# A change to a kernel

A Trainium2 kernel in raw Bass. Each change is traced through the code before it is run; then its result is given, and at the end why.

## The inputs

From the reference program:

~~~python
kernel_name = 'mk_flamingo_gated_d1_seqx_r4_eba8a0'
~~~

The reference program's inputs, by name, type and shape:

~~~text
x: float32 [2, 1024, 256]
ctx_1024: float32 [2, 77, 256]
g_xattn: float32 [1]
g_ffn: float32 [1]
L0_xattn_Wq: float32 [256, 256]
L0_xattn_bq: float32 [256]
L0_xattn_Wk: float32 [256, 256]
L0_xattn_bk: float32 [256]
L0_xattn_Wv: float32 [256, 256]
L0_xattn_bv: float32 [256]
L0_xattn_Wo: float32 [256, 256]
L0_xattn_bo: float32 [256]
L0_ffn_router_w: float32 [256, 8]
L0_ffn_w_in: float32 [8, 256, 256]
L0_ffn_b_in: float32 [8, 256]
L0_ffn_w_out: float32 [8, 256, 256]
L0_ffn_b_out: float32 [8, 256]
~~~

## The kernel

This version passes the check below. Parts that the changes do not touch are left out, as marked.

~~~python
from contextlib import ExitStack
import numpy as np
import concourse.bass as bass
from concourse import mybir
F32 = mybir.dt.float32
F32R = mybir.dt.float32r
F16 = mybir.dt.float16
I32 = mybir.dt.int32
U32 = mybir.dt.uint32
ALU = mybir.AluOpType
ACT = mybir.ActivationFunctionType
AX_X = mybir.AxisListType.X
P = 128
BATCH, SEQ, D = 2, 1024, 256
KV, NH, DH = 77, 16, 16
E, TOPK = 8, 2
TOK = BATCH * SEQ
TILES = TOK // P
BLK = 4
BLOCKS = TILES // BLK
BN = BLK * P
HH = NH // 2
HALF = HH * KV
CH = 5
CS = HALF // CH
CLEN = [CS] * (CH - 1) + [HALF - CS * (CH - 1)]
CHEADS = [(CS * k // KV, (CS * k + CLEN[k] - 1) // KV + 1) for k in range(CH)]
MROW = 32
VW = DH + 1
HT = TILES // BATCH
PAIRS = SEQ * TOPK
NT = (PAIRS - E) // P + E
ALL = BATCH * NT
Q = TOPK * HT
PACK = 8
WORDS = -(-NT // PACK)
XRING = 8
YRING = 4
EPS = 1e-5
AFTER = {
    "project": 1, "z2T_2": 3, "logits_2": 4, "z2T_3": 6, "logits_3": 7, "ranks": 12,
    "slot_list": 17,
    "exp": 8,
    "norm2_2": 1, "residual": 2, "stats2": 3, "take_2": 4, "norm2_3": 5, "softmax_start": 7,
    "softmax_end": 8, "choose_0": 9, "choose_1": 10, "count": 12, "place": 13, "hot_tiles": 14,
    "hot_0": 14, "hot_1": 15, "experts": 16, "list": 17,
    "inv_std": 1,
}
def constants():
    p = np.arange(P)
    parts = {
        "ident": np.eye(P),
        "tri": (p[:, None] < p[None, :]),
        "mask_k": (p[:, None] // DH == np.arange(HH)[None, :]),
        "mask_v": np.stack([(CS * k + p)[:, None] // KV == np.arange(HH) for k in range(CH)], 1),
        "iota_p": np.broadcast_to(p, (P, P)),
        "iota_t": np.broadcast_to(np.arange(NT), (P, NT)),
        "iota_e8": np.broadcast_to(np.arange(E) - E, (P, E)),
        "not_first": np.broadcast_to(np.arange(E * HT) % HT != 0, (P, E * HT)),
        "ones_e": np.ones((P, E)),
        "bits": np.broadcast_to(float(E) ** (np.arange(WORDS * PACK) % PACK), (P, WORDS * PACK)),
        "tok1": p[:, None] + P * np.arange(HT)[None, :] + 1,
        "idle": PAIRS + 1 + p[:, None] + P * np.arange(NT)[None, :],
        "ones_a": np.broadcast_to(((p == 0) | (p == 32))[:, None], (P, P)),
        "ones_b": np.broadcast_to(((p == 64) | (p == 96))[:, None], (P, P)),
        "sel": p[:, None] % MROW == np.arange(HALF) // KV,
    }
    place, cols, at = {}, [], 0
    for name, a in parts.items():
        a = np.asarray(a, np.float32).reshape(P, -1)
        place[name] = (at, at + a.shape[1])
        at += a.shape[1]
        cols.append(a)
    return np.ascontiguousarray(np.concatenate(cols, 1)), place
def build(nc, a, place):
    ctx = ExitStack()
    with ctx:
        early, late = ExitStack(), ExitStack()
        def sb(name, shape, dt, st=ctx):
            return st.enter_context(nc.sbuf_tensor(name, shape, dt))
        def sem(name):
            return ctx.enter_context(nc.semaphore(name))
        n_small = place["sel"][0]
        x_sb = sb("x_sb", [P, TILES, D], F32)
        cst = sb("cst", [P, n_small], F32)
        gates_in = sb("gates_in", [P, 2], F32)
        tg = sb("tg", [P, 2], F32)
        w_hi = [sb(f"w{n}_hi", [P, E * 2 * D], F32R) for n in ("in", "out")]
        w_lo = [sb(f"w{n}_lo", [P, E * 2 * D], F32R) for n in ("in", "out")]
        btab = sb("btab", [P, E * D], F32R)
        ones_a = sb("ones_a", [P, P], F32R)
        ones_b = sb("ones_b", [P, P], F32R)
        tri16 = sb("tri16", [P, 2, P], F16)
        lg = sb("lg", [P, TILES, E], F32)
        zT_hi = sb("zT_hi", [P, 2, BN], F32R)
        zT_lo = sb("zT_lo", [P, 2, BN], F32R)
        c_sb = sb("c_sb", [P, BLK, D], F32)
        wo_hi = sb("wo_hi", [P, 2, D], F32R)
        wo_lo = sb("wo_lo", [P, 2, D], F32R)
        obias = sb("obias", [P, D], F32R)
        stage = sb("stage", [P, 2, 2 * D], F32)
        bcol = sb("bcol", [P, 6], F32)
        brow = sb("brow", [1, D], F32)
# ... lines 104 to 130 left out
        prob = sb("prob", [P, 2 * CH * BN], F32, early)
        at = [0]
        def setup_view(n):
            at[0] += n
            return prob[:, at[0] - n:at[0]]
        ctxT = setup_view(2 * 2 * KV).rearrange("p (k n) -> p k n", k=2)
        ctx_rep = setup_view(2 * 2 * HALF).rearrange("p (k b n) -> p k b n", k=2, b=2)
# ... lines 138 to 141 left out
        def mo(name, shape, dt):
            return sb(name, shape, dt, late)
        pr = mo("pr", [P, HT, E], F32)
        tmp = mo("tmp", [P, HT, E], F32)
# ... lines 146 to 173 left out
        xg = mo("xg", [P, XRING, D], F32)
        xT_hi = mo("xT_hi", [P, 2, D], F32R)
        xT_lo = mo("xT_lo", [P, 2, D], F32R)
        h_sb = mo("h_sb", [P, 2, D], F32)
        hT_hi = mo("hT_hi", [P, 2, D], F32R)
        hT_lo = mo("hT_lo", [P, 2, D], F32R)
        y_sb = mo("y_sb", [P, YRING, D], F32)
        yc = [mo(f"yc{k}", [P, TILES, D], F32) for k in range(TOPK)]
        late.close()
        def pair(name):
            return ctx.enter_context(nc.psum_tensor(name, [P, 2, 512], F32))
        pG = pair("pG")
        pM = pair("pM")
        pS = pair("pS")
        pV = pair("pV")
        pL = [pM, pM, pG, pG]
        pR = [pM, pG]
        z_dram = [nc.dram_tensor(f"z_dram{n}", [SEQ, D], F32, kind="Internal").ap() for n in range(BATCH)]
        y_dram = [nc.dram_tensor(f"y_dram{n}", [PAIRS + NT * P, D], F32, kind="Internal").ap()
# ... lines 193 to 199 left out
        s_xg = [sem(f"s_xg{r}") for r in range(XRING)]
        s_ys = [sem(f"s_ys{r}") for r in range(YRING)]
        s_yc = [sem(f"s_yc{t}") for t in range(TILES // 2)]
        s_out = sem("s_out")
# ... lines 204 to 214 left out
        s_ps, exp_done, pv_ps, normed = sem("s_ps"), sem("exp_done"), sem("pv_ps"), sem("normed")
# ... lines 216 to 219 left out
        hot_ready, tab_ps, ex_ready, idx_ready = sem("hot_ready"), sem("tab_ps"), sem("ex_ready"), sem("idx_ready")
        xT_ps, x_hi, x_lo = sem("xT_ps"), sem("x_hi"), sem("x_lo")
        h_ps, h_ready, hT_ps, h_hi, h_lo = sem("h_ps"), sem("h_ready"), sem("hT_ps"), sem("h_hi"), sem("h_lo")
        y_ps, y_ready, combined, out_ready = sem("y_ps"), sem("y_ready"), sem("combined"), sem("out_ready")
        def c(name):
            lo, hi = place[name]
            return cst[:, lo:hi]
        ident = c("ident")
        x_t = a["x"].rearrange("(b t p) d -> b p t d", p=P, t=BLK)
# ... lines 229 to 231 left out
        def unit(blk, half):
            return (2 * blk + half) % 3
        block = ctx.enter_context(nc.Block())
        @block.sync
        def _(sp):
            def two(w):
                return w.rearrange("(k p) n -> p k n", p=P)
            sp.dma_start(x_sb[:, 0:BLK, :], x_t[0]).then_inc(s_x[0], 16)
            sp.dma_start(ctxT, two(a["ctx_t"])).then_inc(s_ctx, 16)
# ... lines 241 to 271 left out
            for n in range(BATCH):
                for r in range(YRING):
                    sp.wait_ge(s_ys[r], 16 * len(range(r, (n + 1) * NT, YRING)))
                for u in range(n * HT // 2, (n + 1) * HT // 2):
                    for k in range(TOPK):
# ... lines 277 to 283 left out
        def _(pool):
            step = [0]
            def link(ins):
                step[0] += 1
                ins.then_inc(pool_step, 1)
                pool.wait_ge(pool_step, step[0])
            def inv_std(which, n, src, done):
                pool.wait_ge(src, n + 1)
                link(nc.gpsimd.tensor_scalar(veps[:, which, :], mv[:, which, :, 1], EPS, None, ALU.add))
                nc.gpsimd.tensor_tensor(rstd[:, which, :], veps[:, which, :], half[:],
                                        ALU.pow).then_inc(done, 1)
            def split_weights(u0, u1):
                for u in range(u0, u1):
                    e, which = u // 2, u % 2
                    sl = slice(e * 2 * D, (e + 1) * 2 * D)
                    pool.wait_ge(s_stage[u % 2], 16 * (u // 2 + 1))
                    link(nc.gpsimd.tensor_copy(w_hi[which][:, sl], stage[:, u % 2, :]))
                    nc.gpsimd.tensor_tensor(w_lo[which][:, sl], stage[:, u % 2, :],
                                            w_hi[which][:, sl].bitcast(F32),
                                            ALU.subtract).then_inc(stage_used, 1)
# ... lines 304 to 308 left out
            def key_blocks(b, part, dst, done):
                for h in range(2):
                    nc.gpsimd.tensor_tensor(
                        dst[:, b, h, :].rearrange("p (h n) -> p h n", n=KV),
                        part[:, h, b * KV:(b + 1) * KV].unsqueeze(1).broadcast_to([P, HH, KV]),
                        c("mask_k").unsqueeze(2).broadcast_to([P, HH, KV]), ALU.mult).then_inc(done, 1)
# ... lines 315 to 343 left out
            for g in range(2):
                pool.wait_ge(s_bst[g], 64)
                sl = slice(g * BLK * D, (g + 1) * BLK * D)
                src = z2_sb[:].rearrange("p e d -> p (e d)")
                link(nc.gpsimd.tensor_copy(btab[:, sl], src))
# ... lines 349 to 378 left out
            def scatter(j):
                r = j % YRING
                pool.wait_ge(y_ready, j + 1)
                pool.indirect_dma_start(
                    out=y_dram[j // NT], out_offset=bass.IndirectOffsetOnAxis(ap=dst_i[:, j:j + 1], axis=0),
                    in_=y_sb[:, r, :], in_offset=None,
                ).then_inc(s_ys[r], 16)
# ... lines 386 to 396 left out
        def _(act):
            act.wait_ge(s_ctx, 16)
            for k in range(2):
                for b in range(BATCH):
                    last = nc.scalar.activation(
                        ctx_rep[:, k, b, :].rearrange("p (h n) -> p h n", h=HH),
                        ctxT[:, k, b * KV:(b + 1) * KV].unsqueeze(1).broadcast_to([P, HH, KV]), ACT.Copy)
            last.then_inc(rep_ready, 1)
            act.wait_ge(s_wq, 16)
            nc.scalar.activation(wq_hi[:].rearrange("p k n -> p (k n)"), stage[:, 0, :], ACT.Copy).then_inc(wq_h, 1)
            def split_z(b):
                act.wait_ge(zT_ps, 2 * b + 2)
                if b >= 3:
                    act.wait_ge(o_ps, b - 2)
                for k in range(2):
                    nc.scalar.activation(zT_hi[:, k, :], pG[:, k, :], ACT.Copy).then_inc(z_hi, 1)
            def split_q(b, h):
                act.wait_ge(q_ps, 2 * b + h + 1)
                if 2 * b + h >= 3:
                    act.wait_ge(s_ps, CH * (2 * b + h - 2))
                nc.scalar.activation(qT_hi[:, unit(b, h), :], pG[:, h, :], ACT.Identity,
                                     bias=bcol[:, h:h + 1]).then_inc(q_hi, 1)
            def negate_max(b, h):
                act.wait_ge(mT_ps, b + 2 if b else h + 1)
                rows = slice(MROW * h, MROW * h + HH)
                src = pG if b == 0 and h == 0 else pM
                nc.scalar.activation(m_sb[rows, h, :], src[rows, 0, :], ACT.Copy, scale=-1.0).then_inc(m_ready, 1)
            def exp(b, s):
                h, k = s // CH, s % CH
                n = 2 * CH * b + s
                act.wait_ge(s_ps, n + 1)
                if b >= 1 and k == 0:
                    act.wait_ge(pv_ps, BLK * (2 * (b - 1) + h + 1))
                nc.scalar.activation(prob[0:CLEN[k], s * BN:(s + 1) * BN], pS[0:CLEN[k], n % 2, :],
                                     ACT.Exp).then_inc(exp_done, 1)
            def split_c(b):
                act.wait_ge(cT_ps, b + 1)
                act.wait_ge(q_ps, min(2 * (b + 3), 2 * BLOCKS))
                nc.scalar.activation(zT_hi[:], pG[:], ACT.Copy).then_inc(c_hi, 1)
            def copy_z2(b):
                act.wait_ge(z2T_ps, b + 1)
                if b >= 1:
                    act.wait_ge(lg_ps, b)
                nc.scalar.activation(z2T[:], pL[b][:], ACT.Copy).then_inc(z2T_ready, 1)
                nc.scalar.dma_start(z_t[b // 2][b % 2], z2_sb[:]).then_inc(s_zd[b], 16)
            def router_exp(n):
                act.wait_ge(dif_ready, n + 1)
                nc.scalar.activation(tmp[:], pr[:], ACT.Exp).then_inc(e_ready, 1)
            def take_v(n):
                k = n % CH
                act.wait_ge(v_ps, n + 1)
                if n >= BLK:
                    act.wait_ge(v_ready, n - BLK + 1)
                width = 2 * (CHEADS[k][1] - CHEADS[k][0]) * DH
                nc.scalar.activation(c_sb[0:CLEN[k], n % BLK, 0:width], pV[0:CLEN[k], n % 2, 0:width],
                                     ACT.Copy).then_inc(v_raw, 1)
            act.wait_ge(s_bias, 16)
            for b in range(-1, BLOCKS):
                main = b >= 0
                nxt = b + 1 < BLOCKS
                prev = b >= 1
                for s in range(2 * CH):
                    if main:
                        if b == 0 and s == 0:
                            act.wait_ge(v_ps, BATCH * CH)
                            act.wait_ge(cst_ready, 1)
                        exp(b, s)
                    if s == 0 and nxt:
                        split_z(b + 1)
                    if s == 1 and b >= 2:
                        copy_z2(b - 2)
                    if s == 1 and b == -1:
                        for n in range(CH):
                            take_v(n)
                    if s == 2 and nxt:
                        split_q(b + 1, 0)
                    if s == 5 and nxt:
                        split_q(b + 1, 1)
                    if s == 5 and b == -1:
                        for n in range(CH, 2 * CH):
                            take_v(n)
                        act.wait_ge(s_sel, 16)
                        nc.scalar.activation(sel[:], sel_f, ACT.Copy).then_inc(cst_ready, 1)
                        act.wait_ge(m_zero, 2)
                        negate_max(0, 0)
                        nc.scalar.activation(tri16[:, 0, :], c("tri"), ACT.Copy)
                        nc.scalar.activation(ones_a[:], c("ones_a"), ACT.Copy)
                        nc.scalar.activation(ones_b[:], c("ones_b"), ACT.Copy).then_inc(ones_ready, 1)
                        act.wait_ge(s_wo, 16)
                        nc.scalar.activation(wo_hi[:].rearrange("p k n -> p (k n)"), stage[:, 1, :],
                                             ACT.Copy).then_inc(wo_h, 1)
                        act.wait_ge(s_brow, 32)
                        nc.scalar.activation(tg[:], gates_in[:], ACT.Tanh).then_inc(tg_ready, 1)
                    if s == 2 and b == BLOCKS - 1:
                        router_exp(0)
                    if s == (4 if b == BLOCKS - 1 else 6) and prev:
                        split_c(b - 1)
                    if b == 0 and s == 3:
                        negate_max(0, 1)
                if nxt and main:
                    negate_max(b + 1, 0)
                    negate_max(b + 1, 1)
            def x_high(j):
                act.wait_ge(xT_ps, j + 1)
                if j >= 2:
                    act.wait_ge(h_ps, j - 1)
                nc.scalar.activation(xT_hi[:, j % 2, :], pS[:, 0, 0:D], ACT.Copy).then_inc(x_hi, 1)
            def gelu(j):
                act.wait_ge(h_ps, j + 1)
                if j >= 2:
                    act.wait_ge(hT_ps, j - 1)
                nc.scalar.activation(h_sb[:, j % 2, :], pM[:, j % 2, 0:D],
                                     ACT.Gelu_apprx_tanh).then_inc(h_ready, 1)
            def h_high(j):
                act.wait_ge(hT_ps, j + 1)
                if j >= 2:
                    act.wait_ge(y_ps, j - 1)
                nc.scalar.activation(hT_hi[:, j % 2, :], pS[:, 1, 0:D], ACT.Copy).then_inc(h_hi, 1)
            def take_y(j):
                act.wait_ge(y_ps, j + 1)
                if j >= YRING:
                    act.wait_ge(s_ys[j % YRING], 16 * (j // YRING))
                nc.scalar.activation(y_sb[:, j % YRING, :], pV[:, j % 2, 0:D], ACT.Copy).then_inc(y_ready, 1)
            x_high(0)
            split_c(3)
            x_high(1)
            for j in range(ALL + 2):
                if j < ALL:
                    gelu(j)
                if 1 <= j <= ALL:
                    h_high(j - 1)
                if j >= 2:
                    take_y(j - 2)
                if j + 2 < ALL:
                    x_high(j + 2)
                if j == AFTER["z2T_2"]:
                    copy_z2(2)
                if j == AFTER["z2T_3"]:
                    copy_z2(3)
                if j == AFTER["exp"]:
                    router_exp(1)
        @block.vector
        def _(dve):
            step = [0]
            def link(ins):
                step[0] += 1
                ins.then_inc(dve_step, 1)
                dve.wait_ge(dve_step, step[0])
            def stats(which, src, done):
                for i in range(BLK):
                    last = nc.vector.bn_stats(st6[:, which, i, :], src[:, i, :])
                link(last)
                for i in range(BLK):
                    last = nc.vector.bn_aggr(mv[:, which, i, :], st6[:, which, i, :])
                last.then_inc(done, 1)
            def normalise(which, n, src, dst, inv, done):
                dve.wait_ge(inv, n + 1)
                for i in range(BLK):
                    last = nc.vector.tensor_scalar(dst[:, i, :], src[:, i, :], mv[:, which, i, 0:1],
                                                   rstd[:, which, i:i + 1], ALU.subtract, ALU.mult)
                last.then_inc(done, 1)
            def xs(b):
                return x_sb[:, b * BLK:(b + 1) * BLK, :]
            def norm1(b):
                if b >= 1:
                    dve.wait_ge(zT_ps, 2 * b)
                normalise(0, b, xs(b), z_sb, rstd1, z_ready)
            def split_z(b):
                for k in range(2):
                    dve.wait_ge(z_hi, 2 * b + k + 1)
                    nc.vector.tensor_tensor(zT_lo[:, k, :], pG[:, k, :], zT_hi[:, k, :].bitcast(F32),
                                            ALU.subtract).then_inc(z_lo, 1)
            def split_q(b, h):
                dve.wait_ge(q_hi, 2 * b + h + 1)
                u = unit(b, h)
                nc.vector.scalar_tensor_tensor(out=qT_lo[:, u, :], in0=pG[:, h, :], scalar=bcol[:, h:h + 1],
                                               in1=qT_hi[:, u, :].bitcast(F32), op0=ALU.add,
                                               op1=ALU.subtract).then_inc(q_lo, 1)
            def reduce_max(b, h, i):
                n = 8 * b + 4 * h + i
                if b >= 1 and n % 8 == 0:
                    dve.wait_ge(mT_ps, b + 1)
                if n == 0:
                    dve.wait_ge(m_zero, 3)
                for g in range(2):
                    dve.wait_ge(sm_ps, 2 * n + g + 1)
                    nc.vector.tensor_reduce(mx[:, i, MROW * h + 4 * g:MROW * h + 4 * g + 4],
                                            pM[:, g, 0:4 * KV].rearrange("p (h n) -> p h n", n=KV),
                                            AX_X, ALU.max).then_inc(sm_red, 1)
            def normalise_attention(b, h):
                n = 2 * b + h
                dve.wait_ge(pv_ps, BLK * (n + 1))
                v = pV[:].rearrange("p a (t w) -> p (a t) w", t=2)[:, :, 0:HH * VW].rearrange(
                    "p t (h w) -> p t h w", w=VW)
                link(nc.vector.reciprocal(rden[:], v[:, :, :, DH]))
                if b >= 1 and h == 0:
                    dve.wait_ge(cT_ps, b)
                if n == 0:
                    dve.wait_ge(v_ready, BATCH * CH)
                nc.vector.tensor_tensor(
                    c_sb[:, :, h * P:(h + 1) * P].rearrange("p t (h w) -> p t h w", w=DH),
                    v[:, :, :, 0:DH], rden[:].unsqueeze(3).broadcast_to([P, BLK, HH, DH]),
                    ALU.mult).then_inc(normed, 1)
            def split_c(b):
                dve.wait_ge(c_hi, b + 1)
                nc.vector.tensor_tensor(zT_lo[:], pG[:], zT_hi[:].bitcast(F32), ALU.subtract).then_inc(c_lo, 1)
            def residual(b):
                if b == 0:
                    dve.wait_ge(tg_ready, 1)
                dve.wait_ge(o_ps, b + 1)
                x4 = xs(b).rearrange("p (a t) d -> p a (t d)", a=2)
                nc.vector.scalar_tensor_tensor(out=x4, in0=pG[:], scalar=tg[:, 0:1], in1=x4,
                                               op0=ALU.mult, op1=ALU.add).then_inc(x1_ready, 1)
            def stats2(b):
                dve.wait_ge(x1_ready, b + 1)
                if b >= 1:
                    dve.wait_ge(rstd2, b)
                stats(1, xs(b), var2)
            def norm2(b):
                if b >= 1:
                    dve.wait_ge(s_zd[b - 1], 16)
                    dve.wait_ge(z2T_ps, b)
                else:
                    dve.wait_ge(bst_used, 2)
                normalise(1, b, xs(b), z2_sb, rstd2, z2_ready)
            def take_logits(b):
                dve.wait_ge(lg_ps, b + 1)
                nc.vector.tensor_copy(lg[:, b * BLK:(b + 1) * BLK, :].rearrange("p t e -> p (t e)"),
                                      pL[b][:, 0, 0:BLK * E]).then_inc(lg_ready, 1)
# ... lines 626 to 630 left out
            for h in range(2):
                dve.wait_ge(k_ps, h + 1)
                last = nc.vector.tensor_scalar(kT[:, h, :], pS[:, h, 0:2 * KV], bcol[:, 2 + h:3 + h],
                                               DH ** -0.5, ALU.add, ALU.mult)
            link(last)
# ... lines 636 to 664 left out
            def over_e(t):
                return t.unsqueeze(2).broadcast_to([P, HT, E])
            e8 = c("iota_e8").unsqueeze(1).broadcast_to([P, HT, E])
            def softmax_start(n):
                dve.wait_ge(lg_ready, 2 * (n + 1))
                logit = lg[:, n * HT:(n + 1) * HT, :]
                link(nc.vector.tensor_reduce(red1[:], logit, AX_X, ALU.max))
                nc.vector.tensor_tensor(pr[:], logit, over_e(red1[:]), ALU.subtract).then_inc(dif_ready, 1)
            def softmax_end(n):
                dve.wait_ge(e_ready, n + 1)
                link(nc.vector.tensor_reduce(red1[:], tmp[:], AX_X, ALU.add))
                link(nc.vector.reciprocal(red2[:], red1[:]))
                link(nc.vector.tensor_tensor(pr[:], tmp[:], over_e(red2[:]), ALU.mult))
            def choose(n, k):
                hot, top = (m1, m2)[k], ptop[:, k, n * HT:(n + 1) * HT]
                link(nc.vector.tensor_reduce(top, pr[:], AX_X, ALU.max))
                link(nc.vector.tensor_tensor(tmp[:], pr[:], over_e(top), ALU.is_equal))
                link(nc.vector.tensor_tensor(tmp[:], tmp[:], e8, ALU.mult))
                link(nc.vector.tensor_reduce(red1[:], tmp[:], AX_X, ALU.min))
                link(nc.vector.tensor_tensor(hot[:], e8, over_e(red1[:]), ALU.is_equal))
                if k == 0:
                    link(nc.vector.scalar_tensor_tensor(out=pr[:], in0=hot[:], scalar=-2.0, in1=pr[:],
                                                        op0=ALU.mult, op1=ALU.add))
                else:
                    nc.vector.tensor_tensor(m16[:], m1[:], m2[:], ALU.add).then_inc(m_done, 1)
            def count(n):
                dve.wait_ge(rank_ps, n + 1)
                link(nc.vector.tensor_copy(cnt[:], pR[n][:, 1, 0:HT * E].rearrange("p (t e) -> p e t", e=E)))
                link(nc.vector.tensor_tensor_scan(inc[:].rearrange("p e t -> p (e t)"), c("not_first"),
                                                  cnt[:].rearrange("p e t -> p (e t)"), 0.0, ALU.mult, ALU.add))
                nc.vector.tensor_tensor(base[:], inc[:], cnt[:], ALU.subtract)
                link(nc.vector.tensor_scalar(nt_i[:], inc[:, :, HT - 1], float(P - 1), None, ALU.add))
                link(nc.vector.tensor_scalar(nt_s[:], nt_i[:], 7, None, ALU.logical_shift_right))
                link(nc.vector.tensor_copy(nt[:], nt_s[:]))
                link(nc.vector.tensor_tensor_scan(ends[:], c("ones_e"), nt[:], 0.0, ALU.mult, ALU.add))
                link(nc.vector.tensor_tensor(starts[:], ends[:], nt[:], ALU.subtract))
# ... lines 701 to 714 left out
            def hot_tiles(n):
                link(nc.vector.tensor_tensor(hot_a[:], c("iota_t").unsqueeze(1).broadcast_to([P, Q, NT]),
                                             pa[:].unsqueeze(2).broadcast_to([P, Q, NT]), ALU.is_equal))
                for k in range(TOPK):
                    sl = slice(k * HT, (k + 1) * HT)
                    nc.vector.tensor_tensor(val_a[:, sl, :], hot_a[:, sl, :],
                                            c("tok1").unsqueeze(2).broadcast_to([P, HT, NT]), ALU.mult)
            def hot_places(n, k):
                sl = slice(k * HT, (k + 1) * HT)
                nc.vector.tensor_tensor(hot_b[:, sl, :], c("iota_p").unsqueeze(1).broadcast_to([P, HT, P]),
                                        pb[:, sl].unsqueeze(2).broadcast_to([P, HT, P]),
                                        ALU.is_equal).then_inc(hot_ready, 1)
            def experts(n):
                count = WORDS * PACK
                link(nc.vector.tensor_tensor(le[:], c("iota_p")[0:1, 0:count].unsqueeze(2).broadcast_to([1, count, E]),
                                             ends[0:1, :].unsqueeze(1).broadcast_to([1, count, E]), ALU.is_ge))
                link(nc.vector.tensor_reduce(ex_f[:], le[:], AX_X, ALU.add))
                link(nc.vector.scalar_tensor_tensor(out=ex_f[:], in0=ex_f[:], scalar=float(E - 1),
                                                    in1=c("bits")[0:1, :], op0=ALU.min, op1=ALU.mult))
                link(nc.vector.tensor_reduce(word[:], ex_f[:].rearrange("p (a b) -> p a b", b=PACK), AX_X,
                                             ALU.add))
                nc.vector.tensor_copy(ex_i[:, n * WORDS:(n + 1) * WORDS], word[:]).then_inc(ex_ready, 1)
            def list_slots(n):
                sl = slice(n * NT, (n + 1) * NT)
                dve.wait_ge(tab_ps, n + 1)
                link(nc.vector.tensor_copy(tab[:, 0:2, :].rearrange("p a n -> p (a n)"), pR[n][:, 0, 0:2 * NT]))
                nc.vector.tensor_scalar(tab[:, 3, :], tab[:, 1, :], 0.0, float(SEQ), ALU.is_gt, ALU.mult)
                link(nc.vector.tensor_tensor(tab[:, 2, :], tab[:, 0, :], tab[:, 1, :], ALU.add))
                nc.vector.tensor_scalar(src_i[:, sl], tab[:, 2, :], -1.0, 0.0, ALU.add, ALU.max)
                link(nc.vector.scalar_tensor_tensor(out=tab[:, 4, :], in0=tab[:, 2, :], scalar=0.0, in1=c("idle"),
                                                    op0=ALU.is_equal, op1=ALU.mult))
                link(nc.vector.tensor_tensor(tab[:, 3, :], tab[:, 3, :], tab[:, 4, :], ALU.add))
                nc.vector.scalar_tensor_tensor(out=dst_i[:, sl], in0=tab[:, 2, :], scalar=-1.0, in1=tab[:, 3, :],
                                               op0=ALU.add, op1=ALU.add).then_inc(idx_ready, 1)
            for b in range(BLOCKS):
                nxt, prev = b + 1 < BLOCKS, b >= 1
                if b == 0:
                    reduce_max(0, 1, 0)
                    reduce_max(0, 1, 1)
                if nxt:
                    split_z(b + 1)
                if b == 0:
                    reduce_max(0, 1, 2)
                    reduce_max(0, 1, 3)
                    output_bias()
                if b == BLOCKS - 1:
                    take_logits(b - 2)
                    softmax_start(0)
                if prev:
                    normalise_attention(b - 1, 1)
                if b == BLOCKS - 2:
                    take_logits(b - 2)
                if nxt:
                    split_q(b + 1, 0)
                    for i in range(3):
                        reduce_max(b + 1, 0, i)
                    split_q(b + 1, 1)
                    reduce_max(b + 1, 0, 3)
                if b + 2 < BLOCKS:
                    dve.wait_ge(s_x[b + 2], 16)
                    stats(0, xs(b + 2), var1)
                if b == BLOCKS - 1:
                    softmax_end(0)
                    choose(0, 0)
                if prev:
                    split_c(b - 1)
                if b == BLOCKS - 1:
                    choose(0, 1)
                    count(0)
                    place_pairs(0)
                    hot_tiles(0)
                    hot_places(0, 0)
                    hot_places(0, 1)
                if nxt:
                    for i in range(BLK):
                        reduce_max(b + 1, 1, i)
                if b + 2 < BLOCKS:
                    norm1(b + 2)
                if b == BLOCKS - 1:
                    normalise_attention(b, 0)
                    list_slots(0)
                    experts(0)
                if prev:
                    residual(b - 1)
                    stats2(b - 1)
                if nxt:
                    normalise_attention(b, 0)
                if prev and nxt:
                    norm2(b - 1)
            normalise_attention(BLOCKS - 1, 1)
            def x_low(j):
                dve.wait_ge(x_hi, j + 1)
                nc.vector.tensor_tensor(xT_lo[:, j % 2, :], pS[:, 0, 0:D], xT_hi[:, j % 2, :].bitcast(F32),
                                        ALU.subtract).then_inc(x_lo, 1)
            def h_low(j):
                dve.wait_ge(h_hi, j + 1)
                nc.vector.tensor_tensor(hT_lo[:, j % 2, :], pS[:, 1, 0:D], hT_hi[:, j % 2, :].bitcast(F32),
                                        ALU.subtract).then_inc(h_lo, 1)
            def combine(u, k):
                if k == 0:
                    dve.wait_ge(s_yc[u], 16 * TOPK)
                else:
                    dve.wait_ge(combined, u + 1)
                for t in (2 * u, 2 * u + 1):
                    last = nc.vector.scalar_tensor_tensor(
                        out=x_sb[:, t, :], in0=yc[k][:, t, :], scalar=ptop[:, k, t:t + 1],
                        in1=x_sb[:, t, :], op0=ALU.mult, op1=ALU.add)
                last.then_inc((combined, out_ready)[k], 1)
            def scale_top(n):
                top = ptop[:, :, n * HT:(n + 1) * HT]
                link(nc.vector.tensor_scalar(top, top, tg[:, 1:2], None, ALU.mult))
            x_low(0)
            split_c(3)
            x_low(1)
            for j in range(ALL + 2):
                if 1 <= j <= ALL:
                    h_low(j - 1)
                if j + 2 < ALL:
                    x_low(j + 2)
                if j == AFTER["norm2_2"]:
                    norm2(2)
                if j == AFTER["residual"]:
                    residual(3)
                if j == AFTER["stats2"]:
                    stats2(3)
                if j == AFTER["take_2"]:
                    take_logits(2)
                if j == AFTER["norm2_3"]:
                    norm2(3)
                if j == AFTER["softmax_start"]:
                    take_logits(3)
                    softmax_start(1)
                if j == AFTER["softmax_end"]:
                    softmax_end(1)
                if j == AFTER["choose_0"]:
                    choose(1, 0)
                if j == AFTER["choose_1"]:
                    choose(1, 1)
                if j == AFTER["count"]:
                    count(1)
                if j == AFTER["place"]:
                    place_pairs(1)
                if j == AFTER["hot_tiles"]:
                    hot_tiles(1)
                if j == AFTER["hot_0"]:
                    hot_places(1, 0)
                if j == AFTER["hot_1"]:
                    hot_places(1, 1)
                if j == AFTER["list"]:
                    list_slots(1)
                if j == AFTER["experts"]:
                    experts(1)
                if j == NT + 7:
                    scale_top(0)
                elif NT + 8 <= j < NT + 8 + HT:
                    combine((j - NT - 8) // 2, (j - NT - 8) % 2)
            scale_top(1)
            for u in range(HT // 2, TILES // 2):
                combine(u, 0)
                combine(u, 1)
        @block.tensor
        def _(pe):
            def product(out, pairs, extra=None):
                for n, (l, r) in enumerate(pairs):
                    last = nc.tensor.matmul(out, l, r, start=(n == 0), stop=(n == len(pairs) - 1))
                return last
            pe.wait_ge(warm_ready, 1)
            for _ in range(10):
                nc.tensor.matmul(pG[:, 0, :], zT_hi[:, 0, 0:P], zT_hi[:, 0, :], start=True, stop=True)
            pe.wait_ge(s_ctx, 16)
            pe.wait_ge(s_wk, 16)
            for h in range(2):
                product(pS[:, h, 0:2 * KV], [(wk_sb[:, k, h * P:(h + 1) * P], ctxT[:, k, :])
                                             for k in range(2)]).then_inc(k_ps, 1)
            def transpose_z(b):
# ... lines 890 to 896 left out
                for k in range(2):
                    for i in range(BLK):
                        last = nc.tensor.transpose(pG[:, k, i * P:(i + 1) * P],
                                                   z_sb[:, i, k * P:(k + 1) * P], ident)
                    last.then_inc(zT_ps, 1)
            def make_q(b, h):
                pe.wait_ge(z_lo, 2 * b + 2)
                if b == 0:
                    pe.wait_ge(wq_ready, 1)
                cols = slice(h * P, (h + 1) * P)
                product(pG[:, h, :], [(w[:, k, cols], z[:, k, :]) for k in range(2) for w, z in
                                      ((wq_hi, zq_hi), (wq_hi, zq_lo), (wq_lo, zq_hi))]).then_inc(q_ps, 1)
            def head_scores(b, h, i):
# ... lines 910 to 920 left out
                for g in range(2):
                    if n >= 1:
                        pe.wait_ge(sm_red, 2 * n + g - 1)
                    nc.tensor.matmul(pM[:, g, 0:4 * KV], qT_hi[:, unit(b, h), i * P:(i + 1) * P],
                                     kb_hi[:, b // 2, h, g * 4 * KV:(g + 1) * 4 * KV],
                                     start=True, stop=True).then_inc(sm_ps, 1)
            def transpose_max(b):
                pe.wait_ge(sm_red, 16 * (b + 1))
                for i in range(BLK):
                    last = nc.tensor.transpose(pM[0:MROW + HH, 0, i * P:(i + 1) * P], mx[:, i, :], ident)
                last.then_inc(mT_ps, 1)
            def transpose_first_max():
                pe.wait_ge(sm_red, 8)
                pe.wait_ge(q_lo, 2)
                for i in range(BLK):
                    last = nc.tensor.transpose(pG[0:HH, 0, i * P:(i + 1) * P], mx[:, i, 0:HH], ident)
                last.then_inc(mT_ps, 1)
            def scores(b, s):
# ... lines 939 to 947 left out
                if n >= 2:
                    pe.wait_ge(exp_done, n - 1)
                rows = slice(k * CS, k * CS + CLEN[k])
                u, kb = unit(b, h), b // 2
                product(pS[0:CLEN[k], n % 2, :],
                        [(kb_hi[:, kb, h, rows], qT_hi[:, u, :]), (kb_hi[:, kb, h, rows], qT_lo[:, u, :]),
                         (kb_lo[:, kb, h, rows], qT_hi[:, u, :]),
                         (sel[:, rows], m_sb[:, h, :])]).then_inc(s_ps, 1)
            def weigh(b, h, i):
                n = 2 * b + h
                if i == 0:
                    pe.wait_ge(exp_done, 2 * CH * b + CH * (h + 1))
                    if n == 0:
                        pe.wait_ge(v_ready, BATCH * CH + 1)
                        pe.wait_ge(ob_ready, 1)
                    else:
                        pe.wait_ge(normed, n)
                off = (i % 2) * 256
                product(pV[:, i // 2, off:off + HH * VW],
                        [(prob[0:CLEN[k], (h * CH + k) * BN + i * P:(h * CH + k) * BN + (i + 1) * P],
                          vb[0:CLEN[k], b // 2, h, k, :]) for k in range(CH)]).then_inc(pv_ps, 1)
            def transpose_c(b):
                pe.wait_ge(normed, 2 * (b + 1))
                if b >= 1:
                    pe.wait_ge(x1_ready, b)
                pe.wait_ge(q_lo, min(2 * (b + 3), 2 * BLOCKS))
                for k in range(2):
                    for i in range(BLK):
                        last = nc.tensor.transpose(pG[:, k, i * P:(i + 1) * P],
                                                   c_sb[:, i, k * P:(k + 1) * P], ident)
                last.then_inc(cT_ps, 1)
            def project(b):
                pe.wait_ge(c_lo, b + 1)
                if b == 0:
                    pe.wait_ge(ob_ready, 1)
                    pe.wait_ge(ones_ready, 1)
                for i in range(BLK):
                    t = slice(i * P, (i + 1) * P)
                    last = product(pG[:, i // 2, (i % 2) * D:(i % 2 + 1) * D],
                                   [(z[:, k, t], w[:, k, :]) for k in range(2) for z, w in
                                    ((zq_hi, wo_hi), (zq_hi, wo_lo), (zq_lo, wo_hi))]
                                   + [(ones_a[:], obias[:])])
                last.then_inc(o_ps, 1)
            def transpose_z2(b):
# ... lines 992 to 998 left out
                for k in range(2):
                    for i in range(BLK):
                        last = nc.tensor.transpose(pL[b][:, k, i * P:(i + 1) * P],
                                                   z2_sb[:, i, k * P:(k + 1) * P], ident)
                last.then_inc(z2T_ps, 1)
            def logits(b):
                pe.wait_ge(z2T_ready, b + 1)
                if b == 0:
                    pe.wait_ge(s_rw, 16)
                for i in range(BLK):
                    last = product(pL[b][:, 0, i * E:(i + 1) * E],
                                   [(z2T[:, k, i * P:(i + 1) * P], rw[:, k, :]) for k in range(2)])
                last.then_inc(lg_ps, 1)
            def ranks(n):
                pe.wait_ge(m_done, n + 1)
                m = m16[:].rearrange("p t e -> p (t e)")
                nc.tensor.matmul(pR[n][:, 0, 0:HT * E], tri16[:, 0, :], m, start=True, stop=True)
                nc.tensor.matmul(pR[n][:, 1, 0:HT * E], tri16[:, 1, :], m, start=True,
                                 stop=True).then_inc(rank_ps, 1)
            def slot_list(n):
                for k in range(TOPK):
                    pe.wait_ge(hot_ready, TOPK * n + k + 1)
                    for t in range(HT):
                        last = nc.tensor.matmul(pR[n][:, 0, k * NT:(k + 1) * NT], hot_b[:, k * HT + t, :],
                                                val_a[:, k * HT + t, :], start=(t == 0), stop=(t == HT - 1))
                last.then_inc(tab_ps, 1)
            zq_hi, zq_lo = zT_hi, zT_lo
            def make_v(n):
                b, k = n // CH, n % CH
                if n == 0:
                    pe.wait_ge(rep_ready, 1)
                    pe.wait_ge(s_wv, 16)
                if n >= 2:
                    pe.wait_ge(v_raw, n - 1)
                h0, h1 = CHEADS[k]
                product(pV[0:CLEN[k], n % 2, 0:2 * (h1 - h0) * DH].rearrange("p (a v) -> p a v", a=2),
                        [(ctx_rep[:, kk, b, k * CS:k * CS + CLEN[k]],
                          wv_sb[:, kk, :].rearrange("p (a v) -> p a v", a=2)[:, :, h0 * DH:h1 * DH])
                         for kk in range(2)]).then_inc(v_ps, 1)
# ... lines 1038 to 1040 left out
            make_q(0, 0)
            make_q(0, 1)
            for i in range(BLK):
                head_scores(0, 0, i)
                make_v(i + CH)
            make_v(2 * CH - 1)
            transpose_first_max()
            pe.wait_ge(v_raw, BATCH * CH)
            pe.wait_ge(s_wo, 16)
            pe.wait_ge(s_bias, 16)
            product(pV[0:1, 0, 0:D], [(bcol[:, 4 + k:5 + k], stage[:, 1, k * D:(k + 1) * D])
                                      for k in range(2)]).then_inc(bo_ps, 1)
            for b in range(BLOCKS):
                nxt, prev = b + 1 < BLOCKS, b >= 1
                for s in range(2 * CH):
                    if nxt and s == 9:
                        head_scores(b + 1, 1, 3)
                    scores(b, s)
                    if b == 0 and s in (0, 1):
                        head_scores(0, 1, s)
                    if b == 0 and s == 2:
                        head_scores(0, 1, 2)
                        head_scores(0, 1, 3)
                    if b == 0 and s == 3:
                        transpose_max(0)
                    late = b == BLOCKS - 1
                    if nxt and s == 0:
                        transpose_z(b + 1)
                    if prev and s in (1, 2):
                        weigh(b - 1, 1, 2 * s - 2)
                        if late and s == 2:
                            logits(b - 2)
                        weigh(b - 1, 1, 2 * s - 1)
                    if b >= 2 and s == 1:
                        transpose_z2(b - 2)
                    if nxt and s == 2:
                        make_q(b + 1, 0)
                    if b == BLOCKS - 2 and s == 2:
                        logits(b - 2)
                    if late and s == 4:
                        transpose_c(b - 1)
                    if late and s == 7:
                        project(b - 1)
                    if nxt and 3 <= s <= 8:
                        head_scores(b + 1, (s - 3) // 4, (s - 3) % 4)
                    if nxt and s == 5:
                        make_q(b + 1, 1)
                    if prev and not late and s == 8:
                        project(b - 1)
                    if nxt and s == 8:
                        head_scores(b + 1, 1, 2)
                    if nxt and s == 9:
                        transpose_max(b + 1)
                    if s >= 6:
                        weigh(b, 0, s - 6)
                    if prev and not late and s == 6:
                        transpose_c(b - 1)
                    if late and s == 6:
                        ranks(0)
                    if late and s == 9:
                        slot_list(0)
            for i in range(BLK):
                weigh(BLOCKS - 1, 1, i)
            def transpose_x(j):
                pe.wait_ge(s_xg[j % XRING], 16 * (j // XRING + 1))
                if j >= 1:
                    pe.wait_ge(x_lo, j)
                else:
                    pe.wait_ge(exp_done, 2 * CH * BLOCKS)
                for k in range(2):
                    last = nc.tensor.transpose(pS[:, 0, k * P:(k + 1) * P],
                                               xg[:, j % XRING, k * P:(k + 1) * P], ident)
                last.then_inc(xT_ps, 1)
            def layer(out, hi, lo, w, e, ones):
                pairs = [(ones[:], btab[:, bass.ds(e * D, D)])]
                for k in range(2):
                    w_h = w_hi[w][:, bass.ds(e * 2 * D + k * D, D)]
                    w_l = w_lo[w][:, bass.ds(e * 2 * D + k * D, D)]
                    cols = slice(k * P, (k + 1) * P)
                    pairs += [(hi[:, cols], w_h), (lo[:, cols], w_h), (hi[:, cols], w_l)]
                return product(out, pairs)
            def first(j, e):
                pe.wait_ge(x_lo, j + 1)
                if j == 0:
                    pe.wait_ge(idx_ready, 1)
                if j >= 2:
                    pe.wait_ge(h_ready, j - 1)
                layer(pM[:, j % 2, 0:D], xT_hi[:, j % 2, :], xT_lo[:, j % 2, :], 0, e,
                      ones_a).then_inc(h_ps, 1)
            def transpose_h(j):
                pe.wait_ge(h_ready, j + 1)
                if j >= 1:
                    pe.wait_ge(h_lo, j)
                for k in range(2):
                    last = nc.tensor.transpose(pS[:, 1, k * P:(k + 1) * P],
                                               h_sb[:, j % 2, k * P:(k + 1) * P], ident)
                last.then_inc(hT_ps, 1)
            def second(j, e):
                pe.wait_ge(h_lo, j + 1)
                if j >= 2:
                    pe.wait_ge(y_ready, j - 1)
                if j == 0:
                    pe.wait_ge(normed, 2 * BLOCKS)
                layer(pV[:, j % 2, 0:D], hT_hi[:, j % 2, :], hT_lo[:, j % 2, :], 1, e,
                      ones_b).then_inc(y_ps, 1)
            pe.wait_ge(stage_used, 2 * E)
            pe.wait_ge(bst_used, 2)
            expert = {}
            transpose_x(0)
            transpose_c(3)
            transpose_x(1)
            for j in range(ALL + 2):
                if j < ALL:
                    n, l = j // NT, j % NT
                    if l == 0:
                        pe.wait_ge(ex_ready, n + 1)
                    if l % PACK == 0:
                        packed = nc.tensor.value_load(ex_i[0:1, n * WORDS + l // PACK:n * WORDS + l // PACK + 1],
                                                    min_val=0, max_val=E ** PACK - 1)
                    expert[j] = (packed >> (3 * (l % PACK))) & (E - 1)
                    first(j, expert[j])
                if 1 <= j <= ALL:
                    transpose_h(j - 1)
                if j >= 2:
                    second(j - 2, expert[j - 2])
                if j + 2 < ALL:
                    transpose_x(j + 2)
                if j == AFTER["project"]:
                    project(3)
                if j == AFTER["z2T_2"]:
                    transpose_z2(2)
                if j == AFTER["logits_2"]:
                    logits(2)
                if j == AFTER["z2T_3"]:
                    transpose_z2(3)
                if j == AFTER["logits_3"]:
                    logits(3)
                if j == AFTER["ranks"]:
                    ranks(1)
                if j == AFTER["slot_list"]:
                    slot_list(1)
def kernel(**inputs):
    import concourse.bacc as _bacc
    from concourse.bass_utils import run_bass_kernel_spmd as _run
    def rows(name, *shape):
        return np.ascontiguousarray(np.asarray(inputs[name]).reshape(shape))
    def turned(name):
        return np.ascontiguousarray(np.asarray(inputs[name]).T)
    const, place = constants()
    g = [np.asarray(inputs[n]).reshape(1, 1) for n in ("g_xattn", "g_ffn")]
    arrays = {
        "x": rows("x", TOK, D),
        "ctx_t": np.ascontiguousarray(np.asarray(inputs["ctx_1024"]).reshape(BATCH * KV, D).T),
        "wq_t": turned("L0_xattn_Wq"), "wk_t": turned("L0_xattn_Wk"),
        "wv_t": turned("L0_xattn_Wv"), "wo_t": turned("L0_xattn_Wo"),
        "bcol": np.ascontiguousarray(np.concatenate(
            [np.asarray(inputs[f"L0_xattn_b{n}"]).reshape(2, P) for n in "qkv"]).T),
        "bo": rows("L0_xattn_bo", 1, D),
        "gates": np.ascontiguousarray(np.tile(np.concatenate(g, 1), (P, 1))),
        "router": rows("L0_ffn_router_w", D, E),
# ... lines 1201 to 1205 left out
    aps = {n: nc.dram_tensor(f"in_{n}", v.shape, mybir.dt.from_np(v.dtype), kind="ExternalInput").ap()
           for n, v in arrays.items()}
    aps["out"] = nc.dram_tensor("out_0", (TOK, D), F32, kind="ExternalOutput").ap()
    build(nc, aps, place)
    r = _run(nc, [{f"in_{n}": v for n, v in arrays.items()}], core_ids=[0])
    return r.results[0]["out_0"].reshape(BATCH, SEQ, D)
~~~

## The check

Each version is built for the chip and then run in the instruction-level simulator with its race detector on. The run must end, and the outputs must be finite and agree with the reference within bounds. A version can fail by a data race, a semaphore race, a deadlock, NaN or inf, wrong values, a read of memory that it has not written, or a refusal by the build. The simulator fills memory that was never written with NaN and refuses most reads of bytes that still belong to an earlier tile. The race detector takes semaphore waits and drains, with what follows from them, as order. Queue order serves between TensorE's matmuls and transposes, except in the row-tile case below; on another engine it does not order a compute instruction's write after an earlier compute instruction's read, whatever the distance. It also counts as data races, when nothing orders them, two engines on one PSUM bank and 32-partition quadrant, reads included; two matmuls from different row tiles of one tiling mode into one bank and quadrant; and two Pool instructions in which different Q7 cores both read or both write the same 16 partitions, the cores being counted from each operand's start partition. A wait on an engine's compute instruction covers its earlier compute instructions. Most reads of SBUF or PSUM bytes last written under another tensor's name are refused, padding included.

## Change 1, to the kernel above

~~~diff
--- before.py
+++ after.py
@@ -35,7 +35,7 @@
 PACK = 8
 WORDS = -(-NT // PACK)
 XRING = 8
-YRING = 4
+YRING = 8
 EPS = 1e-5
 AFTER = {
     "project": 1, "z2T_2": 3, "logits_2": 4, "z2T_3": 6, "logits_3": 7, "ranks": 12,
@@ -496,11 +496,13 @@
                 if nxt and main:
                     negate_max(b + 1, 0)
                     negate_max(b + 1, 1)
+            def side(j):
+                return slice((j % 2) * D, (j % 2 + 1) * D)
             def x_high(j):
                 act.wait_ge(xT_ps, j + 1)
                 if j >= 2:
                     act.wait_ge(h_ps, j - 1)
-                nc.scalar.activation(xT_hi[:, j % 2, :], pS[:, 0, 0:D], ACT.Copy).then_inc(x_hi, 1)
+                nc.scalar.activation(xT_hi[:, j % 2, :], pS[:, 0, side(j)], ACT.Copy).then_inc(x_hi, 1)
             def gelu(j):
                 act.wait_ge(h_ps, j + 1)
                 if j >= 2:
@@ -511,7 +513,7 @@
                 act.wait_ge(hT_ps, j + 1)
                 if j >= 2:
                     act.wait_ge(y_ps, j - 1)
-                nc.scalar.activation(hT_hi[:, j % 2, :], pS[:, 1, 0:D], ACT.Copy).then_inc(h_hi, 1)
+                nc.scalar.activation(hT_hi[:, j % 2, :], pS[:, 1, side(j)], ACT.Copy).then_inc(h_hi, 1)
             def take_y(j):
                 act.wait_ge(y_ps, j + 1)
                 if j >= YRING:
@@ -802,13 +804,15 @@
                 if prev and nxt:
                     norm2(b - 1)
             normalise_attention(BLOCKS - 1, 1)
+            def side(j):
+                return slice((j % 2) * D, (j % 2 + 1) * D)
             def x_low(j):
                 dve.wait_ge(x_hi, j + 1)
-                nc.vector.tensor_tensor(xT_lo[:, j % 2, :], pS[:, 0, 0:D], xT_hi[:, j % 2, :].bitcast(F32),
+                nc.vector.tensor_tensor(xT_lo[:, j % 2, :], pS[:, 0, side(j)], xT_hi[:, j % 2, :].bitcast(F32),
                                         ALU.subtract).then_inc(x_lo, 1)
             def h_low(j):
                 dve.wait_ge(h_hi, j + 1)
-                nc.vector.tensor_tensor(hT_lo[:, j % 2, :], pS[:, 1, 0:D], hT_hi[:, j % 2, :].bitcast(F32),
+                nc.vector.tensor_tensor(hT_lo[:, j % 2, :], pS[:, 1, side(j)], hT_hi[:, j % 2, :].bitcast(F32),
                                         ALU.subtract).then_inc(h_lo, 1)
             def combine(u, k):
                 if k == 0:
@@ -1103,12 +1107,13 @@
                 weigh(BLOCKS - 1, 1, i)
             def transpose_x(j):
                 pe.wait_ge(s_xg[j % XRING], 16 * (j // XRING + 1))
-                if j >= 1:
-                    pe.wait_ge(x_lo, j)
+                if j >= 2:
+                    pe.wait_ge(x_lo, j - 1)
                 else:
                     pe.wait_ge(exp_done, 2 * CH * BLOCKS)
+                at = (j % 2) * D
                 for k in range(2):
-                    last = nc.tensor.transpose(pS[:, 0, k * P:(k + 1) * P],
+                    last = nc.tensor.transpose(pS[:, 0, at + k * P:at + (k + 1) * P],
                                                xg[:, j % XRING, k * P:(k + 1) * P], ident)
                 last.then_inc(xT_ps, 1)
             def layer(out, hi, lo, w, e, ones):
@@ -1129,10 +1134,11 @@
                       ones_a).then_inc(h_ps, 1)
             def transpose_h(j):
                 pe.wait_ge(h_ready, j + 1)
-                if j >= 1:
-                    pe.wait_ge(h_lo, j)
+                if j >= 2:
+                    pe.wait_ge(h_lo, j - 1)
+                at = (j % 2) * D
                 for k in range(2):
-                    last = nc.tensor.transpose(pS[:, 1, k * P:(k + 1) * P],
+                    last = nc.tensor.transpose(pS[:, 1, at + k * P:at + (k + 1) * P],
                                                h_sb[:, j % 2, k * P:(k + 1) * P], ident)
                 last.then_inc(hT_ps, 1)
             def second(j, e):
~~~

### Trace

1. The diff, hunk by hunk.
 - `YRING = 8`: `y_sb` goes from 4 to 8 slots of D fp32 (4 KiB to 8 KiB per partition), and `s_ys` from 4 to 8 semaphores. It alters the indices in `take_y`, `scatter` and the sync waits.
 - ACT: a new `side(j)`, columns 0:256 or 256:512. `x_high` reads `pS[:, 0, side(j)]` and `h_high` reads `pS[:, 1, side(j)]`.
 - DVE: the same `side(j)` for `x_low` and `h_low`.
 - PE `transpose_x`: the write goes to `at = (j % 2) * D` in `pS[:, 0]`. The wait changes from `x_lo` >= j (j >= 1) to `x_lo` >= j-1 (j >= 2), and j = 1 now takes the `exp_done` branch.
 - PE `transpose_h`: the same column offset in `pS[:, 1]`. The wait changes from `h_lo` >= j (j >= 1) to `h_lo` >= j-1 (j >= 2).

2. YRING semaphore counts. NT = (2048 - 8)//128 + 8 = 23 and ALL = 46. `take_y(8)` waits `s_ys[0]` >= 16, which is scatter 0; `take_y(45)` has slot 5 and waits `s_ys[5]` >= 80, the five scatters 5, 13, 21, 29, 37. The sync wait for n = 0, r = 7 is 16 * len(range(7, 23, 8)) = 32, scatters 7 and 15. Can scatter 23, in the same slot, fill that count early? `take_y(23)` itself waits `s_ys[7]` >= 16 * 2 = 32, and scatter 23 waits `y_ready` >= 24, so both earlier scatters have landed first. For r = 6 the value is 48 (6, 14, 22), and scatter 30 comes behind `take_y(30)`, which waits 48. The counts agree.

3. YRING space and bytes. `y_sb` grows by 4 KiB and pushes `yc` along by 4 KiB in the late region. The total cannot be formed, because lines 104 to 130 and 146 to 173 are left out. `take_y(j)` writes all D columns of slot j % 8 before `scatter(j)` reads it, and the wait on `y_ready` gives the order. Slots 4 to 7 are therefore never read before being written. `take_y(0)` waits `y_ps` >= 1, from `second(0)`, behind the PE's last `weigh`; this closes the use of `prob` by the PE in the reused region. Uses by unprinted early tensors cannot be settled here.

4. Operands. `pS` is `[P, 2, 512]` fp32, so index 0 is one whole 2 KiB bank and index 1 the next. Column 256 + 128 + 128 = 512 stays inside the bank. Both parities of `side(j)` therefore lie in the same bank: the x side has only bank 0 and the h side only bank 1. The outputs are 128 partitions, all four quadrants. Byte addresses of the two parities are disjoint, and the reader and writer use the same parity for the same j: j = 0 columns 0:256, j = 1 columns 256:512.

5. Do the has_written bits matter? The transposes overwrite and nothing accumulates in these columns, so clearing the bits of the other half loses no data. That question is settled without harm.

6. Does the wait for x protect the bytes? `transpose_x(2)` writes 0:256 again and waits `x_lo` >= 1, i.e. `x_low(0)`, which itself waits `x_hi` >= 1. In a middle trip `transpose_x(20)` waits `x_lo` >= 19, meaning `x_low(18)`, the last reader of that half. `transpose_x(45)` waits 44, which is `x_low(43)`. By bytes the double buffering is right.

7. Does it protect the bank? The Trainium skill's page on PSUM says that accesses by two engines to one bank and 32-partition quadrant collide even at disjoint columns, and that guarding must go by bank and quadrant, not address. So the question is whether the PE can write one half while ACT or DVE reads the other.
 First trips on the PE: `transpose_x(0)`, `transpose_c(3)`, `transpose_x(1)`. After `transpose_x(0)` raises `xT_ps` to 1, ACT runs `x_high(0)` with `act.wait_ge(xT_ps, j + 1)` and reads bank 0 columns 0:256; then DVE runs `x_low(0)` on the same columns.
 `transpose_x(1)` writes bank 0 columns 256:512. Its waits are `s_xg[1]` >= 16 and `exp_done` >= 2 * 5 * 4 = 40. All 40 exps precede `x_high(0)` on ACT, so `exp_done` says nothing of it.

8. Could `transpose_c(3)` in between supply the order? It waits `normed` >= 8, `x1_ready` >= 3 and `q_lo` >= 8. The eighth `normed` comes from `normalise_attention(BLOCKS - 1, 1)`, which DVE issues just before `x_low(0)`. `residual(2)` gives the third `x1_ready`, in the main loop, also before `x_low(0)`. `q_lo` is older. None covers `x_high(0)` or `x_low(0)`. Could `s_xg[1]` do it? The body of `gather` is left out, so this one pair is checked against others below.

9. Later x trips. `transpose_x(2)` is issued after `first(0)`, whose wait is `x_lo` >= 1; its own is also `x_lo` >= 1. Meanwhile `x_high(1)` needs `xT_ps` >= 2 and `x_low(1)` needs `x_hi` >= 2; both read columns 256:512 of bank 0, and the PE writes columns 0:256. `x_lo` >= 2 is waited for only in `first(1)`, the next trip, after `transpose_x(2)`. In the old text the wait `x_lo` >= 2 stood in front of `transpose_x(2)` and closed exactly this. It is gone, and nothing printed replaces it.

10. The h side. PE trip j = 2 issues `first(2)`, then `transpose_h(1)`, then `second(0)`. `transpose_h(1)` waits `h_ready` >= 2 and now nothing on `h_lo`. `first(2)` waits `x_lo` >= 3 and `h_ready` >= 1.
 On ACT the order is trip 1: `gelu(1)`, `h_high(0)`, `x_high(3)`. So `h_ready` = 2 comes before `h_high(0)`. `x_lo` >= 3 comes from `x_low(2)`, issued on DVE in trip 0, ahead of `h_low(0)` in trip 1; `x_high(2)` is in ACT's trip 0, ahead of `h_high(0)`. Hence `h_high(0)` and `h_low(0)`, which read bank 1 columns 0:256, are unordered with the PE's write to columns 256:512 of bank 1. `h_lo` >= 1 is waited for only in `second(0)`, one instruction group later. This pair does not depend on `gather` for order.

11. Deadlock. Every changed wait is weaker than before or a ring wait that earlier scatters meet. `take_y(8)` needs scatter 0, which needs only `y_ready` >= 1 and Pool reaching it. No new cycle shows.

12. Weighing. The lowered waits order the bytes but not the banks. From `transpose_x(1)` against `x_high(0)`, then `transpose_x(2)` against `x_high(1)`/`x_low(1)`, and `transpose_h(1)` against `h_high(0)`/`h_low(0)`, the PE writes a PSUM bank that another engine is reading in the same quadrants with no order between them. The check counts that as a data race. Space for 4 KiB more remains an open but smaller doubt. The forecast is a failure by a PSUM bank conflict, met first at the start of the expert phase.

Verdict before the run: it fails with a data race (chance of passing: 3 in 100).

### Result

The version failed with a data race.

~~~text
PsumBankConflict: PSUM bank conflict (core 0): PE WRITE(pS) and the earlier DVE READ(pS) both use PSUM bank 4, partitions 0-31, and nothing orders them: the earlier instruction is DVE instruction #249 and engine PE is only synchronized with DVE instructions through #248.
Prior Instruction I-1880 : DVE TensorTensor wait:S[x_hi]>=1 out=[dt.float32r@xT_lo_set:[[512, 128], [1, 256]]] in=[dt.float32@pS_set:[[1024, 128], [1, 256]], dt.float32@xT_hi_set:[[512, 128], [1, 256]]] op=AluOpType.subtract  update:S[x_lo]++1
Current Instruction I-3160 :  PE Matmult wait:S[exp_done]>=40 out=[dt.float32@pS_set+256:[[1024, 128], [1, 128]]] in=[dt.float32@cst_set:[[846, 128], [1, 128]], dt.float32@xg_set+256:[[2048, 128], [1, 128]]] start_tensor_calc=True stop_tensor_calc=True is_transpose=True tile_size=(128, 128) tile_position=(0, 0) 
~~~

## Why change 1 failed

Another version passed the same check. Against the failing version (the hunks that bear on the fault; 2 others are left out):

~~~diff
--- before.py
+++ after.py
@@ -804,15 +802,13 @@
                 if prev and nxt:
                     norm2(b - 1)
             normalise_attention(BLOCKS - 1, 1)
-            def side(j):
-                return slice((j % 2) * D, (j % 2 + 1) * D)
             def x_low(j):
                 dve.wait_ge(x_hi, j + 1)
-                nc.vector.tensor_tensor(xT_lo[:, j % 2, :], pS[:, 0, side(j)], xT_hi[:, j % 2, :].bitcast(F32),
+                nc.vector.tensor_tensor(xT_lo[:, j % 2, :], pS[:, 0, 0:D], xT_hi[:, j % 2, :].bitcast(F32),
                                         ALU.subtract).then_inc(x_lo, 1)
             def h_low(j):
                 dve.wait_ge(h_hi, j + 1)
-                nc.vector.tensor_tensor(hT_lo[:, j % 2, :], pS[:, 1, side(j)], hT_hi[:, j % 2, :].bitcast(F32),
+                nc.vector.tensor_tensor(hT_lo[:, j % 2, :], pS[:, 1, 0:D], hT_hi[:, j % 2, :].bitcast(F32),
                                         ALU.subtract).then_inc(h_lo, 1)
             def combine(u, k):
                 if k == 0:
@@ -1107,13 +1103,12 @@
                 weigh(BLOCKS - 1, 1, i)
             def transpose_x(j):
                 pe.wait_ge(s_xg[j % XRING], 16 * (j // XRING + 1))
-                if j >= 2:
-                    pe.wait_ge(x_lo, j - 1)
+                if j >= 1:
+                    pe.wait_ge(x_lo, j)
                 else:
                     pe.wait_ge(exp_done, 2 * CH * BLOCKS)
-                at = (j % 2) * D
                 for k in range(2):
-                    last = nc.tensor.transpose(pS[:, 0, at + k * P:at + (k + 1) * P],
+                    last = nc.tensor.transpose(pS[:, 0, k * P:(k + 1) * P],
                                                xg[:, j % XRING, k * P:(k + 1) * P], ident)
                 last.then_inc(xT_ps, 1)
             def layer(out, hi, lo, w, e, ones):
@@ -1134,11 +1129,10 @@
                       ones_a).then_inc(h_ps, 1)
             def transpose_h(j):
                 pe.wait_ge(h_ready, j + 1)
-                if j >= 2:
-                    pe.wait_ge(h_lo, j - 1)
-                at = (j % 2) * D
+                if j >= 1:
+                    pe.wait_ge(h_lo, j)
                 for k in range(2):
-                    last = nc.tensor.transpose(pS[:, 1, at + k * P:at + (k + 1) * P],
+                    last = nc.tensor.transpose(pS[:, 1, k * P:(k + 1) * P],
                                                h_sb[:, j % 2, k * P:(k + 1) * P], ident)
                 last.then_inc(hT_ps, 1)
             def second(j, e):
~~~

The rule comes from the PSUM skill page and the check: guard PSUM by bank and quadrant, not by address. The message confirms it.

`x_low(0)` reads `pS[:, 0, side(0)]`, columns 0:256. `transpose_x(1)` writes columns 256:512 of the same 2 KiB bank, bank 4 by the message. The split `at = (j % 2) * D` parts the bytes but not the bank.

For j = 1, the edited `if j >= 2:` falls to `pe.wait_ge(exp_done, 2 * CH * BLOCKS)`, the printed `S[exp_done]>=40`, which says nothing of DVE's `x_low`. The preceding `transpose_c(3)` waits `normed` >= 8. The instruction raising that is `normalise_attention(BLOCKS - 1, 1)`, directly before `x_low(0)`; this fits PE being synchronized with DVE through #248 while I-1880 is #249.

The passing kernel was protected by `if j >= 1: pe.wait_ge(x_lo, j)`. The repair restores that wait, and `pe.wait_ge(h_lo, j)` in `transpose_h`. This is a real order, so it cures the fault; returning to columns 0:D goes with it but is not what orders the engines.

A chip would be harmed whenever the accesses overlap: the PSUM page has a TensorE write and a VectorE read in one bank and quadrant raising `PSUM_COLLISION` even at disjoint columns, with mostly wrong data read.

The trace in hindsight. The forecast was right. Step 7 decided it, with step 8 ruling out `transpose_c(3)` as the missing order.

Step 9's "waited for only in `first(1)`" is false: `transpose_x(3)` also waits `x_lo` >= 2. Step 10's "`h_lo` >= 1 is waited for only in `second(0)`" is false: `transpose_h(2)` also waits `h_lo` >= 1. Both extra waits come after the accesses at issue, so the findings stand.

Step 8 left `gather` open; the message shows that `s_xg[1]` gave no order after `x_low(0)`. The `transpose_x(2)` and `transpose_h(1)` conflicts were not run; the passing version has neither, its waits being restored. That version keeps `YRING = 8`, which settles step 3's doubts on space and early tensors for the check.

To carry over. When PSUM double buffering is made from two column halves of one bank and a wait is loosened to match, check whether another engine can still be reading the other half: disjoint columns do not replace the wait.
